# A change to a kernel

A Trainium2 kernel in raw Bass for eight cores. Each change is traced through the code before it is run; then its result is given, and at the end why.

## The inputs

From the reference program:

~~~python
kernel_name = 'mk_vit_tower_d1_tok_img256_r4_ca8fe8'
~~~

The reference program's inputs, by name, type and shape, before any split over the cores:

~~~text
x: float32 [16, 1, 224, 224]
L0_tok_W: float32 [64, 64]
L0_tok_b: float32 [64]
L0_attn_Wk: float32 [64, 64]
L0_attn_Wq: float32 [64, 64]
L0_attn_Wv: float32 [64, 64]
L0_attn_Wlr: float32 [64, 1]
L0_attn_blr: float32 [1]
L0_attn_Ws: float32 [2, 64, 64]
L0_attn_bs: float32 [2, 64]
L0_ffn_ln1_w: float32 [64]
L0_ffn_ln2_w: float32 [64]
L0_ffn_wq: float32 [64, 64]
L0_ffn_wk: float32 [32, 64]
L0_ffn_wv: float32 [32, 64]
L0_ffn_wo: float32 [64, 64]
L0_ffn_router_w: float32 [8, 64]
L0_ffn_w1: float32 [8, 170, 64]
L0_ffn_w2: float32 [8, 64, 170]
L0_ffn_w3: float32 [8, 170, 64]
~~~

## The kernel

This version passes the check below. Parts that the changes do not touch are left out, as marked.

~~~python
from contextlib import ExitStack
import numpy as np
import concourse.bass as bass
from concourse import mybir
F32 = mybir.dt.float32
F32R = mybir.dt.float32r
BF16 = mybir.dt.bfloat16
ALU = mybir.AluOpType
ACT = mybir.ActivationFunctionType
AX = mybir.AxisListType
IMAGES = 16
CORES = 8
OWN = IMAGES // CORES
SIDE = 28
TOK = SIDE * SIDE
TP = 112
NT = TOK // TP
D = 64
PATCH = 8
NH, NKV, HD = 4, 2, 16
QK = (NH + NKV) * HD
NE, HID = 8, 170
PAIRS = NE // 2
MAIN = 128
TAIL = HID - MAIN
TAIL_W = 64 + TAIL
PAIR_W = 2 * MAIN + TAIL_W
CHUNKS = [(0, 4), (4, 7)]
HALF = IMAGES * TOK // 2
WIDE = 512
GROUP_W = [WIDE] * (HALF // WIDE) + [HALF % WIDE]
GROUPS = len(GROUP_W)
GROUP_AT = [sum(GROUP_W[:g]) for g in range(GROUPS)]
CHUNK = 128
BANK = 512
def key_chunks(qt):
    keys, n = (qt + 1) * TP, -(-(qt + 1) * TP // BANK)
    return [(k * keys // n, (k + 1) * keys // n) for k in range(n)]
FILLS = sum(len(key_chunks(qt)) for qt in range(NT)) * NH
LEAST = 256
LR, WD, MAX_ALR, EPS_ADAM = 0.001, 0.01, 0.1, 1e-8
EPS_LN, EPS_RMS, EPS_TOP = 1e-5, 1e-6, 1e-9
NEG = -1e30
Q_ROWS = 128
C_ID = 0
C_MEAN = C_ID + 128
C_LESS0 = C_MEAN + 128
C_HALF = C_LESS0 + D
C_FIRST = C_HALF + NT
C_MASK = C_FIRST
C_SELH = C_MASK + TP
C_SELL = C_SELH + 3 * 128
C_PAIR = C_SELL + 3 * 128
C_DEN = C_PAIR + PAIRS * 128
C_FOLD = C_DEN + 128
C_LOW64 = C_FOLD + 64
C_LOW32 = C_LOW64 + 1
C_MAXROW = C_LOW32 + 1
C_RANK = C_MAXROW + NH
C_ALL = C_RANK + NT * NE
F_TOK, F_KV, F_W1, F_W1T, F_KT, F_COLS = 0, D, 3 * D, 4 * D, 5 * D, 7 * D
F_BTOK, F_B0, F_B1, F_BLR, F_WLR = range(F_COLS, F_COLS + 5)
F_ALL = F_COLS + 5
def shape_constants():
    c = np.zeros((128, C_ALL), np.float32)
    c[:, C_ID:C_ID + 128] = np.eye(128)
    c[:TP, C_MASK:C_MASK + TP] = np.triu(np.full((TP, TP), NEG), 1)
    for out in range(3):
        for r in range(128):
            part, d = (r % 64) // 16, r % 16
            src = (out * 2 + r // 64) * HD + d
            low = part % 2 if out < 2 else part // 2
            c[src, (C_SELL if low else C_SELH) + out * 128 + r] = 1
    for p in range(PAIRS):
        for r in range(128):
            e = 2 * p + r // 64
            c[e, C_PAIR + p * 128 + r] = 1
            c[32 + e, C_PAIR + p * 128 + r] = 1
    for r in range(128):
        c[32 * (r // 32) + HD, C_DEN + r] = 1
    c[:, C_FOLD:C_FOLD + 64] = np.concatenate([np.eye(64), np.eye(64)])
    c[64:, C_LOW64] = -1
    c[32:64, C_LOW32] = -1
    for h in range(NH):
        c[64 + h, C_MAXROW + h] = -1
    c[:, C_RANK:C_RANK + NT * NE] = np.tile(np.arange(NE, 0, -1), NT)
    c[:, C_HALF:C_HALF + NT] = -0.5
    c[:64, C_MEAN:C_MEAN + 64] = 1 / D
    c[64:, C_MEAN + 64:C_MEAN + 128] = 1 / D
    for f in range(1, D):
        c[f, C_LESS0 + f] = 1
        c[0, C_LESS0 + f] = -1
    inv = 1.0 / 10000.0 ** (np.arange(0, HD, 2, dtype=np.float32) / HD)
    freqs = np.outer(np.arange(TOK, dtype=np.float32), inv)
    emb = np.concatenate([freqs, freqs], -1)
    sign = np.where(np.arange(HD) < HD // 2, -1, 1).astype(np.float32)
    cos = np.tile(np.cos(emb).T, (NH + NKV, 1))
    sin = np.tile((np.sin(emb) * sign).T, (NH + NKV, 1))
    return c, np.stack([cos, sin], 1).astype(np.float32)
class Steps:
    def __init__(self, eng, sem):
        self.eng, self.sem, self.start, self.n, self.base = eng, sem, 0, 0, 0
    def round(self, i, per, done=0):
        self.n, self.base = done, self.start + i * per
    def link(self, ins):
        self.n += 1
        ins.then_inc(self.sem, 1)
        self.eng.wait_ge(self.sem, self.base + self.n)
def vit_block(nc, A):
    ctx = ExitStack()
    with ctx:
        def sb(name, shape, dt=F32):
            return ctx.enter_context(nc.sbuf_tensor(name, shape, dt))
        def sem(name):
            return ctx.enter_context(nc.semaphore(name))
        con = sb("con", [128, C_ALL])
        rope = sb("rope", [QK, 2, TOK])
        sel = sb("sel", [128, 6, 128], F32R)
        selp = sb("selp", [40, PAIRS, 128], F32R)
        idb = sb("idb", [TP, TP], BF16)
        maskb = sb("maskb", [TP, TP], BF16)
        ident = con[:, C_ID:C_ID + 128]
        tokw = sb("tokw", [128, D])
        ws = sb("ws", [128, 2, D + 1])
        nws = sb("nws", [128, 2, D + 1])
        wq_pair = sb("wq_pair", [128, 128])
        centre = sb("centre", [128, D])
        ln_bias = sb("ln_bias", [128, 2])
        NV = NKV * HD
        NA = 2 * QK
        NB = NE
        araw = sb("araw", [128, NA + NV])
        attnw = sb("attnw", [128, NA + NV])
        rraw = sb("rraw", [128, NB])
        wr = sb("wr", [128, 2 * NB], F32R)
        lnw = sb("lnw", [128, 2])
# ... lines 137 to 156 left out
        kx = each("kx", [Q_ROWS, NKV, TOK], F32R)
# ... lines 158 to 164 left out
        def first(name, shape):
            return first_room.enter_context(nc.sbuf_tensor(name, shape, F32))
        wide = lambda name: first(name, [128, WIDE])
# ... lines 168 to 188 left out
        h2, x2 = each("h2", rows), each("x2", rows)
        qx = each("qx", [Q_ROWS, NH, TOK], F32R)
        pv = sb("pv", [128, TOK])
        yn = sb("yn", [128, TOK])
        sq2 = sb("sq2", rows)
        xd2 = sb("xd2", [TP, NT, 2, D])
        xm = each("xm", [128, TOK], F32R)
        xmh = sb("xmh", [128, TOK], F32R)
        wth = xmh[0:40, :]
        early_room = ExitStack()
        def early(name, shape, dt=F32):
            return early_room.enter_context(nc.sbuf_tensor(name, shape, dt))
        early_each = lambda name, shape: [early(f"{name}_{i}", shape) for i in range(OWN)]
        both = lambda name: early(name, [128, TOK])
        queries, silu_1, silu_2, recall_1, recall_2 = [both(n) for n in ("queries", "silu_1", "silu_2", "recall_1", "recall_2")]
        with_1 = both("with_1")
        xc, xsq, xa, xln = [both(n) for n in ("xc", "xsq", "xa", "xln")]
        rs_a, rs_ln = both("rs_a"), both("rs_ln")
        qkh, qkl = [[early(f"{n}_{i}", [QK, TOK], F32R) for i in range(OWN)] for n in ("qkh", "qkl")]
        qk = early_each("qk", [QK, TOK])
        qk_sin = [yn[0:QK, :], pv[0:QK, :]]
        early_room.close()
        pt = sb("pt", [128, 2, NH, TOK])
        bw = sb("bw", [128, 2, 448])
        su = sb("su", [128, 2, 448])
        hh = sb("hh", [128, 2, 3, 448])
        zz = sb("zz", [128, 2, 448])
        zacc = sb("zacc", [128, TOK])
        P = ctx.enter_context(nc.psum_tensor("P", [128, 8, BANK], F32))
        B_DZ, B_Z1, B_KMV, B_Z2, B_DA, B_XS = 0, 2, 3, 4, 5, 6
        GRAD_AT = BANK // 2
        flat = P[:, :, :].rearrange("p b n -> p (b n)")
        def tiles(b):
            return P[0:TP, b, 0:NT * D].rearrange("p (t f) -> p t f", f=D)
        def tok_cols(c):
            t0, t1 = CHUNKS[c]
            return slice(t0 * TP, t1 * TP)
        def width(c):
            return (CHUNKS[c][1] - CHUNKS[c][0]) * TP
        def in_turn(order, **stages):
            for name in order:
                next(stages[name], None)
            for stage in stages.values():
                for _ in stage:
                    pass
        def fold_out(end, c, t):
            return P[0:TP, 2 + t, 0:D] if end else P[0:TP, c, t * D:(t + 1) * D]
        def second_pass(recall, memory, prepare, residual, maxima, shift, scores, after, route, spread, experts, finish):
            in_turn(MEMORY_TURN, o=recall(), m=memory(), p=prepare(0), q=prepare(1), d=residual(), x=maxima(0))
            in_turn(SCORE_TURN, u=shift(0), s=scores(0), x=maxima(1), t=shift(1))
            in_turn(SCORE_TURN2, s=scores(1), a=after(0), r=route(0), w=spread(0))
            in_turn(EXPERT_TURN, e=experts(0), a=after(1), r=route(1), v=spread(1))
            in_turn(EXPERT_TURN2, e=experts(1), f=finish(0), g=finish(1))
        signals = {
            "loaded": "each of FIRST_LOADS has landed",
            "own_in": "the patch weights and this core's own patches have landed",
            **{f"patch_in{k}": f"sync: part {k} of all images' patches has landed" for k in range(PATCH_LOADS)},
            "later_loaded": "each of LATER_LOADS has landed",
            "pool_set": "Pool: one memset done (Pool's own order)",
            "first_set": "Pool: the memsets that the first stage reads are done",
            "set_done": "Pool: the remaining memsets are done",
            "dve_steps": "DVE: one step of a chain of dependent DVE instructions done",
            "bias_ps": "PE: mean of the patch bias",
            "fold_w_ps": "PE: both layers' weights folded with the key projection",
            "less0_ps": "PE: Wk with feature 0's row taken off the others",
            "centre_ready": "DVE: centred patch weights and bias",
            "fw_ready": "DVE: the folded first-pass weights",
            "masks_ready": "DVE: selection, identity and causal mask copies",
            "high_parts": "ACT: high part of weight block n (SPLIT)",
            "weights_split": "DVE: low part of weight block n (SPLIT)",
            "hc_ps": "PE: centred tokens of group g",
            "hsq_ready": "ACT: their squares",
            "var_ps": "PE: variance of each token, on every feature's row",
            "log_ready": "ACT: ln(variance + eps)",
            "rs1_ready": "ACT: 1 / standard deviation",
            "x1f_ready": "DVE: normalised tokens, over the group's patches",
            "own_ps": "PE: own image's tokens, token-major",
            "own_saved": "ACT: the same in SBUF",
            "own_var": "DVE: their variance",
            "own_rstd": "Pool: their 1 / standard deviation",
            "own_ready": "DVE: own image's normalised tokens",
            "xt_ps": "PE: both own images' normalised tokens, feature-major",
            "xt_saved": "ACT, then DVE: one chunk of them in SBUF",
            "z1_ps": "PE: layer 1's pre-activation",
            "early_ps": "PE: the tokens' part of layer 2's pre-activation (odd counts), of the error (even counts)",
            "kmv_ps": "PE: keys - values + silu of layer 1",
            "z2_ps": "PE: layer 2's pre-activation",
# ... lines 276 to 365 left out
        S = {name: sem(name) for name in signals}
# ... lines 367 to 378 left out
        SP = [{name: sem(f"{name}_{i}") for name in in_prepare} for i in range(OWN)]
        RING = [[0, 1, 2, 3], [4, 5]]
        AFTER_BANK = [4, 0]
        DEN_BANK = [4, 6]
        def qk_bank(i, c):
            return 4 * i + (0 if c else 2)
        def spread_bank(i, o):
            return 4 * i + (2 if o == 1 else 0)
        OWN_FROM = 4
        OWN_BANK = [4 + (OWN_FROM + 2 + i) % 4 for i in range(OWN)]
        SHIFT_BANK = [6, 4]
        SPREAD_BANK = [4, 0]
        XT_BANK = B_DZ
        H_BANK = [B_Z2, B_KMV]
        QUERY_BANK = [B_Z1, 1]
        H2_BANK = 6
        BIAS_BANK = 7
        XC_BANK, LAYER1_BANK, LAYER2_BANK, VAR_BANK = 0, 4, 2, 4
        REST_BANK = 6
        def spread_rows(eng, copy, i, o, c):
            dst, first, b = kx[i] if o == 2 else qx[i], 0 if o == 2 else 2 * o, spread_bank(i, o) + c
            eng.wait_ge(SP[i][f"spread{c}_ps"], o + 1)
            copy(dst[0:64, first, tok_cols(c)], P[0:64, b, 0:width(c)])
            copy(dst[0:64, first + 1, tok_cols(c)],
                 P[64:128, b, 0:width(c)]).then_inc(SP[i][f"rows{c}_ready"], 1)
        block = ctx.enter_context(nc.Block())
        D_AFTER, D_ROUTER = 2, 23
        SPLIT = [(rraw[:], wr[:, 0:NB], wr[:, NB:], 1)]
# ... lines 407 to 409 left out
        FIRST_LOADS = ((fraw[:], A["fw"]), (con[:, 0:C_FIRST], A["con"][:, 0:C_FIRST]), (ws[:], A["ws"]))
        LATER_LOADS = ((con[:, C_FIRST:], A["con"][:, C_FIRST:]), (rope[:], A["rope"]), (wq_pair[:], A["wq"]),
# ... lines 412 to 433 left out
        def _(pool):
# ... lines 435 to 446 left out
            pool.drain().then_inc(S["set_done"], 1)
            pool.wait_ge(S["loaded"], 16 * len(FIRST_LOADS))
            half = con[0:TP, C_HALF:C_HALF + NT]
            for i in range(OWN):
# ... lines 451 to 453 left out
            def rstd(stats, asked, given, count):
                pool.wait_ge(asked, count)
                nc.gpsimd.tensor_tensor(stats[:, 3, :], stats[:, 2, :], half, ALU.pow).then_inc(given, 1)
                pool.wait_ge(given, count)
            def recall():
                pool.wait_ge(S["nws_ready"], 1)
                for k in range(OWN):
                    nc.gpsimd.memset(qx[k][64:, :, :].bitcast(F32), 0.0).then_inc(S["qx_zero"], 1)
                yield
            def memory():
                yield
            def prepare(i):
                yield
            def residual():
                pool.wait_ge(S["qx_zero"], OWN)
                pool.wait_ge(S["smax_read"], 1)
                for c in range(2):
                    cols = tok_cols(c)
                    pool.wait_ge(S["xc_saved"], c + 1)
                    pool.wait_ge(S["xrs_ready"], 2 + c + 1)
                    if c:
                        pool.wait_ge(S["xln_ready"], c)
                    nc.gpsimd.tensor_tensor(xln[:, cols], xc[:, cols], rs_ln[:, cols], ALU.mult).then_inc(S["xln_ready"], 1)
                pool.wait_ge(S["xln_ready"], 2)
                yield
            def maxima(i):
                yield
            def shift(i):
                yield
            def scores(i):
                for n, (kb, q0, q1) in enumerate(PIECES):
                    if n:
                        yield
                    if q0 == kb * TP:
                        for hp in range(2):
                            pool.wait_ge(S["exp_done"], i * 22 + 2 * n + hp + 1)
                            d = pt[0:TP, kb % 2, 2 * hp:2 * hp + 2, kb * TP:(kb + 1) * TP]
                            nc.gpsimd.affine_select(out=d, in_=d, compare_op=ALU.is_ge, fill=0.0, base=0,
                                                    pattern=[[0, 2], [1, TP]], channel_multiplier=-1
                                                    ).then_inc(S["diag_done"], 1)
                    yield
            def after(i):
                for k in range(2):
                    yield
                rstd(st2, S["var_post"], S["rstd_post"], i + 1)
                yield
            def route(i):
                yield
            def spread(i):
                yield
            def finish(i):
                yield
            def experts(j):
                for n in range(27):
                    if n % 3 == 2 and n > 2:
# ... lines 509 to 519 left out
                        ins = nc.gpsimd.tensor_tensor(zacc[:, cols], before, zz[:, g % 2, 0:w], ALU.add)
                        ins.then_inc(S["z_added"], 2 if p == 1 else 1)
                        pool.wait_ge(S["z_added"], 8 * j + g + 1)
                    yield
            second_pass(recall, memory, prepare, residual, maxima, shift, scores, after, route, spread, experts, finish)
        @block.tensor
        def _(pe):
            mm = nc.tensor.matmul
            def transposes(src, rows, b, ready):
                for c, (t0, t1) in enumerate(CHUNKS):
                    for t in range(t0, t1):
                        last = nc.tensor.transpose(P[0:rows, b + c, (t - t0) * TP:(t - t0 + 1) * TP],
                                                   src(t), ident[0:TP, 0:TP])
                    last.then_inc(ready, 1)
            pe.wait_ge(S["loaded"], 16 * len(FIRST_LOADS))
            pe.wait_ge(S["first_set"], 1)
            mm(P[:, 4, 0:1], con[:, C_MEAN:C_MEAN + 128], fraw[:, F_BTOK:F_BTOK + 1],
# ... lines 537 to 542 left out
            def tiled(b, lhs, rhs, ready):
                for t in range(NT):
                    last = mm(P[0:TP, b, t * D:(t + 1) * D], lhs(t), rhs, start=True, stop=True)
                last.then_inc(ready, 1)
            def own_tokens(i):
                pe.wait_ge(S["own_in"], 32)
                if OWN_FROM + i >= 2:
                    pe.wait_ge(S["log_ready"], OWN_FROM + i - 1)
                tiled(OWN_BANK[i], lambda t: own[:, i * TOK + t * TP:i * TOK + (t + 1) * TP], tokw[:], S["own_ps"])
            def same_half(bank, weights, moving, g, first, last):
                for r in halves:
                    ins = mm(P[r, bank, 0:GROUP_W[g]], weights(r), moving[r, :], start=first, stop=last)
                return ins
            def other_half(bank, weights, moving, g, first, last):
                for k, r in enumerate(halves):
                    ins = mm(P[halves[1 - k], bank, 0:GROUP_W[g]], weights[r, :], moving[r, :], start=first, stop=last)
                return ins
            def centred(g):
                for k in range(PATCH_LOADS):
                    if load_columns(k)[0] == GROUP_AT[g]:
                        pe.wait_ge(S[f"patch_in{k}"], 16)
                if g >= 4:
                    pe.wait_ge(S["x1f_ready"], g - 3)
                other_half(g % 4, w_tok, x1f[:, cols_of(g)], g, True, True).then_inc(S["hc_ps"], 1)
            def variances(g):
                pe.wait_ge(S["hsq_ready"], g + 1)
                if OWN_FROM + 2 <= g < OWN_FROM + 2 + OWN:
                    pe.wait_ge(S["own_saved"], g - OWN_FROM - 1)
                if g >= 4:
                    pe.wait_ge(S["log_ready"], g - 3)
                same_half(4 + g % 4, lambda r: con[r, C_MEAN + r.start:C_MEAN + r.stop], hsq[g % 2][:, 0:GROUP_W[g]], g, True,
                          True).then_inc(S["var_ps"], 1)
# ... lines 575 to 584 left out
            def to_rows(src, g, banks, at, weights, turned_back):
                for j in range(GROUP_W[g] // CHUNK):
                    for k, r in enumerate(halves):
                        for c in halves:
                            tok = slice(j * CHUNK + c.start, j * CHUNK + c.stop)
                            last = mm(P[c, banks[k], at + j * D:at + (j + 1) * D], src[r, tok], weights(r),
                                      start=True, stop=True)
                last.then_inc(S[turned_back], 1)
            def gradient(g):
                pe.wait_ge(S["dz_saved"], 2 * g + 2)
                pe.wait_ge(S["xs_saved"], 2 * g + 2)
                n = 2 * GROUP_W[g] // CHUNK
                for t in range(n):
                    for c in halves:
                        for k, r in enumerate(halves):
                            last = mm(P[c, B_DZ + 1 - k, GRAD_AT:GRAD_AT + 2 * D], xs_rows[g % 2][r, t, c],
                                      dz_rows[r, t, :], start=t == 0, stop=t == n - 1)
                last.then_inc(S["grad_ps"], 1)
# ... lines 603 to 606 left out
            for g in range(GROUPS + 1):
# ... lines 608 to 619 left out
                if g < GROUPS:
                    other_half(B_Z2, w_kw1, x, g, True, False).then_inc(S["early_ps"], 1)
                if g >= 1:
                    same_half(B_DA, lambda r: w_w1t[r, :], dz2f[:, 0:GROUP_W[g - 1]], g - 1, True,
# ... lines 624 to 633 left out
                if g < GROUPS:
# ... lines 635 to 638 left out
                    pe.wait_ge(S["curve1"], 3 * g + 1)
                    other_half(B_KMV, w_kmv, x, g, True, False).then_inc(S["early_ps"], 1)
                    pe.wait_ge(S["early_ps"], 2 * g + 1)
                    same_half(B_Z2, lambda r: w_w1[r, :], s1, g, False, True).then_inc(S["z2_ps"], 1)
                    if g >= 1:
                        pe.wait_ge(S["xs_saved"], 2 * g)
# ... lines 645 to 655 left out
                if g < GROUPS:
                    pe.wait_ge(S["early_ps"], 2 * g + 2)
                    same_half(B_KMV, own_half, s1, g, False, True).then_inc(S["kmv_ps"], 1)
                if g >= 1:
                    gradient(g - 1)
# ... lines 661 to 670 left out
            last.then_inc(S["gfold_ps"], 1)
            pe.wait_ge(S["later_loaded"], 16 * len(LATER_LOADS))
            def by_image(bank, weights, moving, c, first=True, last=True):
                for r in halves:
                    ins = mm(P[r, bank, 0:width(c)], weights(r), moving[r, tok_cols(c)], start=first, stop=last)
                return ins
# ... lines 677 to 679 left out
            def recall():
                pe.wait_ge(S["nws_ready"], 1)
                pe.wait_ge(S["h_saved"], 2)
                for c in range(2):
                    pe.wait_ge(S["q_saved"], c + 1)
                    by_image(LAYER1_BANK + c, lambda r: nws[r, 0, 0:D], queries, c).then_inc(S["recall1_ps"], 1)
                for c in range(2):
                    pe.wait_ge(S["a1_ready"], c + 1)
                    by_image(LAYER2_BANK + c, lambda r: nws[r, 1, 0:D], recall_1, c).then_inc(S["recall2_ps"], 1)
                yield
            def memory():
# ... lines 691 to 693 left out
                for c, (t0, t1) in enumerate(CHUNKS):
# ... lines 695 to 698 left out
                    pe.wait_ge(S["xsq_ready"], c + 1)
                    by_image(VAR_BANK + c, lambda r: con[r, C_MEAN + r.start:C_MEAN + r.stop], xsq, c).then_inc(S["xvar_ps"], 1)
                yield
                pe.wait_ge(S["attnw_ready"], 1)
# ... lines 703 to 716 left out
            def turned(src):
                return lambda t: src[:, t, :, :].rearrange("p a f -> p (a f)")
            def prepare(i):
                b = 4 * i
                S = SP[i]
                if not i:
                    pe.wait_ge(weights_split, len(SPLIT))
                pe.wait_ge(S["rope_read"], 1)
                for t in range(NT):
# ... lines 726 to 731 left out
                for o in range(3):
                    for c in range(2):
# ... lines 734 to 740 left out
                        bank = spread_bank(i, o) + c
                        mm(P[:, bank, 0:width(c)], sel[0:QK, o, :], qkh[i][:, tok_cols(c)], start=True, stop=False)
                        mm(P[:, bank, 0:width(c)], sel[0:QK, 3 + o, :], qkl[i][:, tok_cols(c)], start=False,
                           stop=True).then_inc(S[f"spread{c}_ps"], 1)
                    yield
            def residual():
                for c, (t0, t1) in enumerate(CHUNKS):
                    pe.wait_ge(SP[1][f"rows{c}_ready"], 2)
                    pe.wait_ge(S["xln_ready"], c + 1)
                    for t in range(t0, t1):
                        last = nc.tensor.transpose(P[0:TP, REST_BANK + c, (t - t0) * 128:(t - t0 + 1) * 128],
                                                   xln[:, t * TP:(t + 1) * TP], ident)
                    last.then_inc(S["rest_ps"], 1)
                yield
            def maxima(i):
                pe.wait_ge(S["qx_zero"], OWN)
                if i:
                    for c in range(2):
                        pe.wait_ge(SP[1][f"rows{c}_ready"], 3)
                pe.wait_ge(S["masks_ready"], 1)
                pe.wait_ge(SP[i]["rows0_ready"], 3)
                pe.wait_ge(SP[i]["rows1_ready"], 3)
                ring, f = RING[i], 0
                for qt in range(NT):
                    for h in range(NH):
                        for k0, k1 in key_chunks(qt):
                            if f >= len(ring):
                                pe.wait_ge(S["smax_read"], FILLS * i + f + 1 - len(ring))
                            wide = max(k1 - k0, LEAST)
                            diag = max(k0, qt * TP)
                            o = ring[f % len(ring)] * BANK - k0
                            last = mm(flat[0:TP, o + k0:o + k0 + wide], qx[i][:, h, qt * TP:(qt + 1) * TP],
                                      kx[i][:, h // 2, k0:k0 + wide], start=True, stop=diag >= k1)
                            if diag < k1:
                                last = mm(flat[0:TP, o + diag:o + k1], idb[:],
                                          maskb[:, diag - qt * TP:k1 - qt * TP], start=False, stop=True)
                            last.then_inc(S["smax_ps"], 1)
                            f += 1
                            yield
            def shift(i):
                pe.wait_ge(S["max_ready"], i + 1)
                if not i:
                    pe.wait_ge(S["rest_saved"], 2 * OWN)
                for c, (t0, t1) in enumerate(CHUNKS):
                    for t in range(t0, t1):
                        last = mm(P[64:96, SHIFT_BANK[i] + c, (t - t0) * TP:(t - t0 + 1) * TP], mx[i][:, t, :],
                                  ident[0:TP, 0:TP], start=True, stop=True)
                    last.then_inc(S["mxt_ps"], 1)
                yield
            def scores(i):
                if i:
# ... lines 792 to 806 left out
                def values(n):
                    kb, q0, q1 = PIECES[n]
                    pe.wait_ge(S["exp_done"], 22 * i + 2 * n + 2)
                    if q0 == kb * TP:
                        pe.wait_ge(S["diag_done"], 14 * i + 2 * kb + 2)
                    c = q0 >= 448
                    for h in range(NH):
                        last = mm(P[32 * h:32 * h + 32, 6 + c, q0 - 448 * c:q1 - 448 * c], v1[i][:, kb, h // 2, :],
                                  pt[0:TP, kb % 2, h, q0:q1], start=(kb == 0), stop=(kb == (6 if c else 3)))
                    last.then_inc(S["pv_ps"], 1)
# ... lines 817 to 841 left out
            def route(i):
                b = AFTER_BANK[i]
                pe.wait_ge(S["xd2_ready"], i + 1)
                transposes(turned(xd2), 128, b, S["xd2_ps"])
                yield
                pe.wait_ge(S["xm_ready"], 2 * i + 2)
                for t in range(NT):
                    last = mm(P[0:TP, b, t * 2 * NE:(t + 1) * 2 * NE], xm[i][:, t * TP:(t + 1) * TP], wr[:],
                              start=True, stop=True)
                last.then_inc(S["logit_ps"], 1)
                yield
            def spread(i):
                pe.wait_ge(S["wt_ready"], i + 1)
                transposes(lambda t: wt[:, t, :], 40, SPREAD_BANK[i], S["wt_ps"])
                yield
# ... lines 857 to 906 left out
            def finish(j):
                for c, (t0, t1) in enumerate(CHUNKS):
                    end = (j, c) == LAST_GROUP[:2]
                    pe.wait_ge(S["z_added"], 8 * j + 4 * c + (3 if end else 4))
                    if j:
                        pe.wait_ge(S["out_ready"], c + 1)
# ... lines 913 to 926 left out
        def _(act):
            copy = lambda out, in_: nc.scalar.activation(out, in_, ACT.Copy)
            def evacuate(dst, rows, b, ps, ready, i, per, n, S=S):
                for c in range(2):
                    act.wait_ge(S[ps], i * per + n + c)
                    copy(dst[0:rows, tok_cols(c)], P[0:rows, b + c, 0:width(c)]).then_inc(S[ready], 1)
            nc.scalar.preload_act_table_set("natural_log_exp_and_others")
            def own_saved(i):
                act.wait_ge(S["own_ps"], i + 1)
                copy(h_of[i], tiles(OWN_BANK[i])).then_inc(S["own_saved"], 1)
            def curve(dst, bank, func, bias, scale, w):
                return nc.scalar.activation(dst[:, 0:w], P[:, bank, 0:w], func, bias=bias, scale=scale)
            def row_tiles(at, w):
                return P[:, B_XS:B_XS + 2, at:at + w // 2].rearrange("p h (j f) -> p h j f", f=D)
            def rows_saved(dst, first, at, w, n, skip=0):
                act.wait_ge(S["xs_turned"], n)
                m = w // CHUNK
                rows = dst[:, 0:2 * m, first + skip:first + D].rearrange("p (h j) f -> p h j f", h=2)
                copy(rows, row_tiles(at, w)[:, :, :, skip:]).then_inc(S["xs_saved"], 1)
            def squares(g):
                act.wait_ge(S["hc_ps"], g + 1)
                curve(hsq[g % 2], g % 4, ACT.Square, bias_tok[:], 1.0, GROUP_W[g]).then_inc(S["hsq_ready"], 1)
            def high_part(n):
                raw, high, low, ln = SPLIT[n]
                nc.scalar.activation(high, raw, ACT.Copy, scale=lnw[:, ln:ln + 1]).then_inc(S["high_parts"], 1)
# ... lines 952 to 967 left out
            def layer1(g):
                w, k = GROUP_W[g], g % 2
                act.wait_ge(S["z1_ps"], g + 1)
                curve(si1[k], B_Z1, ACT.Silu, b_0, 1.0, w).then_inc(S["curve1"], 1)
                if g >= 1:
                    act.wait_ge(S["slope1"], g)
                curve(t1, B_Z1, ACT.Tanh, half_bias[:, 0:1], 0.5, w).then_inc(S["curve1"], 1)
                act.wait_ge(S["curve1"], 3 * g + 1)
                nc.scalar.activation(si1m[:, 0:w], si1[k][:, 0:w], ACT.Copy, bias=-1.0).then_inc(S["curve1"], 1)
            layer1(0)
            for g in range(GROUPS):
# ... lines 979 to 990 left out
                if g == 1:
                    act.wait_ge(S["later_loaded"], 16 * len(LATER_LOADS))
                    nc.scalar.activation(attnw[:], araw[:], ACT.Copy, scale=lnw[:, 0:1]).then_inc(S["attnw_ready"], 1)
                if 2 <= g <= len(SPLIT) + 1:
# ... lines 995 to 1020 left out
                def logs(c, dst, which, scale):
                    act.wait_ge(S["xvar_ps"], c + 1)
                    nc.scalar.activation(dst[:, tok_cols(c)], P[:, VAR_BANK + c, 0:width(c)], ACT.Ln, bias=ln_bias[:, which:which + 1],
                                         scale=scale).then_inc(S["xlog_ready"], 1)
                def inverse_roots(c, dst, n):
                    act.wait_ge(S["xlog_ready"], n)
                    nc.scalar.activation(dst[:, tok_cols(c)], dst[:, tok_cols(c)], ACT.Exp, scale=-0.5).then_inc(S["xrs_ready"], 1)
# ... lines 1028 to 1039 left out
            def prepare(i):
                if i:
                    yield
                for c in range(2):
                    act.wait_ge(SP[i]["rope_done"], c + 1)
                    copy(qkh[i][:, tok_cols(c)], qk[i][:, tok_cols(c)]).then_inc(SP[i]["qkh_ready"], 1)
                    if not i:
                        yield
# ... lines 1048 to 1057 left out
            def residual():
                for c, (t0, t1) in enumerate(CHUNKS):
                    act.wait_ge(S["rest_ps"], c + 1)
                    src = P[0:TP, REST_BANK + c, 0:(t1 - t0) * 128].rearrange("p (t i f) -> p t i f", i=OWN, f=D)
                    for i in range(OWN):
                        copy(x2[i][:, t0:t1, :], src[:, :, i, :]).then_inc(S["rest_saved"], 1)
                yield
            def maxima(i):
                yield
            def shift(i):
                act.wait_ge(S["mxt_ps"], 2 * i + 1)
                for h in range(NH):
                    nc.scalar.activation(qx[i][64:96, h, tok_cols(0)], P[64:96, SHIFT_BANK[i], 0:width(0)], ACT.Copy,
                                         scale=con[64:96, C_MAXROW + h:C_MAXROW + h + 1]
                                         ).then_inc(S["mrow_act"], 1)
                yield
# ... lines 1074 to 1093 left out
            def after(i):
                for c in range(2):
                    cols = tok_cols(c)
                    act.wait_ge(S["den_ps"], 2 * i + c + 1)
                    nc.scalar.activation(yn[:, cols], P[:, DEN_BANK[i] + c, 0:width(c)], ACT.Ln).then_inc(S["den_log"], 1)
                    act.wait_ge(S["den_log"], 2 * i + c + 1)
                    nc.scalar.activation(yn[:, cols], yn[:, cols], ACT.Exp, scale=-1.0).then_inc(S["rden_ready"], 1)
                yield
            def route(i):
                if i:
                    act.wait_ge(S["wts_ready"], 2 * i)
                evacuate(xmh, 128, AFTER_BANK[i], "xd2_ps", "xmh_ready", i, 2, 1)
                yield
                act.wait_ge(S["logit_read"], i + 1)
                nc.scalar.activation(rt[:, 1, :, :], rt[:, 0, :, :], ACT.Exp).then_inc(S["exp_r"], 1)
                yield
            def spread(i):
                evacuate(wth, 40, SPREAD_BANK[i], "wt_ps", "wth_ready", i, 2, 1)
                yield
            def finish(i):
                yield
# ... lines 1115 to 1134 left out
        def _(dve):
            V = nc.vector
            chain = Steps(dve, S["dve_steps"])
            link = chain.link
            def over_tiles(s, n=D):
                return s.unsqueeze(2).broadcast_to([TP, NT, n])
            def variance(src, centre, var, link, st, sq, xc=None):
                if centre:
                    link(V.reduce_sum(st[:, 0, :], src, axis=AX.X))
                    link(V.scalar_tensor_tensor(xc, over_tiles(st[:, 0, :]), -1.0 / D, src, ALU.mult, ALU.add))
                    src = xc
                link(V.tensor_tensor(sq, src, src, ALU.mult))
                link(V.reduce_sum(st[:, 5, :], sq, axis=AX.X))
                V.tensor_scalar(st[:, 2, :], st[:, 5, :], 1.0 / D, EPS_LN if centre else EPS_RMS, ALU.mult,
                                ALU.add).then_inc(var, 1)
            dve.wait_ge(S["loaded"], 16 * len(FIRST_LOADS))
            dve.wait_ge(S["first_set"], 1)
            link(V.reduce_sum(fmean[:], fraw[:, F_TOK:F_TOK + D], axis=AX.X))
# ... lines 1153 to 1169 left out
            for half in range(2):
                V.tensor_copy(wk_less0[D:2 * D, half * D:(half + 1) * D], con[D:2 * D, C_ID + D:C_ID + 2 * D])
            for r in halves:
                V.tensor_tensor(centre[r, :], ident[r, r], con[r, C_MEAN + r.start:C_MEAN + r.stop], ALU.subtract)
            def low_part(n):
                raw, high, low, ln = SPLIT[n]
                dve.wait_ge(S["high_parts"], n + 1)
                V.scalar_tensor_tensor(low, raw, lnw[:, ln:ln + 1], high.bitcast(F32), ALU.mult,
                                       ALU.subtract).then_inc(S["weights_split"], 1)
            for g in range(GROUPS):
                if g in OWN_AT:
                    i = OWN_AT.index(g)
                    dve.wait_ge(S["own_saved"], i + 1)
                    variance(h_of[i], True, S["own_var"], link, st[i], own_sq[i][:], own_mid[i][:])
                dve.wait_ge(S["rs1_ready"], g + 1)
                V.scalar_tensor_tensor(x1f[:, cols_of(g)], P[:, g % 4, 0:GROUP_W[g]], bias_tok[:],
                                       rs1[g % 2][:, 0:GROUP_W[g]], ALU.add, ALU.mult).then_inc(S["x1f_ready"], 1)
            for i in range(OWN):
                dve.wait_ge(S["own_rstd"], i + 1)
                V.tensor_tensor(x1_of[i], own_mid[i][:], over_tiles(st[i][:, 3, :]), ALU.mult).then_inc(S["own_ready"], 1)
            dve.wait_ge(S["later_loaded"], 16 * len(LATER_LOADS))
            dve.wait_ge(S["set_done"], 1)
            V.tensor_copy(sel[:], con[:, C_SELH:C_SELH + 768].rearrange("p (o r) -> p o r", o=6))
            V.tensor_copy(selp[:], con[0:40, C_PAIR:C_PAIR + PAIRS * 128].rearrange("p (o r) -> p o r", o=PAIRS))
            V.tensor_copy(idb[:], con[0:TP, C_ID:C_ID + TP])
            V.tensor_copy(maskb[:], con[0:TP, C_MASK:C_MASK + TP]).then_inc(S["masks_ready"], 1)
            def before_first(g):
                w = GROUP_W[g]
                dve.wait_ge(S["da_ps"], g + 1)
                V.tensor_tensor(dsum[:, 0:w], P[:, B_DA, 0:w], error[:, 0:w], ALU.add).then_inc(S["dsum_ready"], 1)
                dve.wait_ge(S["slope1"], g + 1)
                dve.wait_ge(S["dsum_ready"], g + 1)
                V.scalar_tensor_tensor(dz1f[:, 0:w], u1[g % 2][:, 0:w], -2.0, dsum[:, 0:w], ALU.add,
                                       ALU.mult).then_inc(S["dz1_ready"], 1)
            def slope1(g):
                w, k = GROUP_W[g], g % 2
                dve.wait_ge(S["curve1"], 3 * g + 3)
                V.scalar_tensor_tensor(u1[k][:, 0:w], t1[:, 0:w], -1.0, si1m[:, 0:w], ALU.add,
                                       ALU.mult).then_inc(S["slope1"], 1)
            def add_gradient(g):
                dve.wait_ge(S["grad_ps"], g + 1)
                src = P[:, B_DZ:B_DZ + 2, GRAD_AT:GRAD_AT + 2 * D]
                if g:
                    dve.wait_ge(S["grad_added"], g)
                    ins = V.tensor_tensor(gparts[:], gparts[:], src, ALU.add)
                else:
                    ins = V.tensor_copy(gparts[:], src)
                ins.then_inc(S["grad_added"], 1)
            def weighted_rows(g, first, n):
                dve.wait_ge(S["dz_turned"], n)
                dve.wait_ge(S["alr_ready"], g + 1)
                if g >= 1:
                    dve.wait_ge(S["grad_ps"], g)
                w, t = GROUP_W[g], 2 * GROUP_AT[g] // CHUNK
                m = w // CHUNK
                src = P[:, B_DZ:B_DZ + 2, 0:w // 2].rearrange("p h (j f) -> p h j f", f=D)
                rates = alr_rows[:, t:t + 2 * m].rearrange("p (h j) -> p h j", h=2).unsqueeze(3).broadcast_to([128, 2, m, D])
                dst = dz_rows[:, 0:2 * m, first:first + D].rearrange("p (h j) f -> p h j f", h=2)
                V.scalar_tensor_tensor(dst, rates, 1.0, src, ALU.add, ALU.mult).then_inc(S["dz_saved"], 1)
            for g in range(GROUPS):
                w, k = GROUP_W[g], g % 2
# ... lines 1231 to 1238 left out
                dve.wait_ge(S["curve2"], 3 * g + 1)
                V.tensor_tensor(error[:, 0:w], P[:, B_KMV, 0:w], si2[:, 0:w], ALU.add).then_inc(S["kmv_used"], 1)
                dve.wait_ge(S["curve2"], 3 * g + 3)
                V.scalar_tensor_tensor(u2[:, 0:w], t2[:, 0:w], -1.0, si2m[:, 0:w], ALU.add,
# ... lines 1243 to 1260 left out
            dve.wait_ge(S["grad_added"], GROUPS)
            V.tensor_tensor(gsum[:], gparts[:, 0, :], gparts[:, 1, :], ALU.add).then_inc(S["gsum_ready"], 1)
            dve.wait_ge(S["gfold_ps"], 1)
            link(V.tensor_scalar(gacc[:, :, 0:D], P[:, B_DA:B_DA + 2, 0:D], -MAX_ALR / (2 * D), None, ALU.mult))
# ... lines 1265 to 1271 left out
            def twice(dup, src, stats, ready, at=3):
                V.tensor_tensor(dup[:], src.unsqueeze(2).broadcast_to([TP, NT, 2, D]),
                                stats[:, at, :].unsqueeze(2).unsqueeze(3).broadcast_to([TP, NT, 2, D]),
                                ALU.mult).then_inc(ready, 1)
            def low_parts(dst, high, low, b, given, ready, i, S=S):
                r = dst.shape[0]
                for c in range(2):
                    dve.wait_ge(S[given], 2 * i + c + 1)
                    V.scalar_tensor_tensor(dst[:, tok_cols(c)], high[:, tok_cols(c)].bitcast(F32),
                                           con[0:r, low:low + 1], P[0:r, b + c, 0:width(c)], ALU.mult,
                                           ALU.add).then_inc(S[ready], 1)
            post = Steps(dve, S["post_steps"])
            router = Steps(dve, S["route_steps"])
            def recall():
                for c in range(2):
                    cols = tok_cols(c)
                    dve.wait_ge(S["q_saved"], c + 1)
                    dve.wait_ge(S["recall_silu1"], c + 1)
                    V.tensor_tensor(recall_1[:, cols], silu_1[:, cols], queries[:, cols], ALU.add).then_inc(S["a1_ready"], 1)
                dve.wait_ge(S["h_saved"], 2)
                for c in range(2):
                    cols = tok_cols(c)
                    dve.wait_ge(S["a1_ready"], c + 1)
                    V.tensor_tensor(with_1[:, cols], recall_1[:, cols], h_own[:, cols], ALU.add).then_inc(S["with_1"], 1)
                for c in range(2):
                    cols = tok_cols(c)
                    dve.wait_ge(S["with_1"], c + 1)
                    dve.wait_ge(S["recall_silu2"], c + 1)
                    V.tensor_tensor(recall_2[:, cols], with_1[:, cols], silu_2[:, cols], ALU.add).then_inc(S["recalled"], 1)
                yield
            def memory():
                for c, (t0, t1) in enumerate(CHUNKS):
                    dve.wait_ge(S["h2_ps"], c + 1)
                    src = P[0:TP, H2_BANK + c, 0:(t1 - t0) * 128].rearrange("p (t i f) -> p t i f", i=OWN, f=D)
                    for i in range(OWN):
                        V.tensor_copy(h2[i][:, t0:t1, :], src[:, :, i, :]).then_inc(S["h2_saved"], 1)
                for c in range(2):
                    cols = tok_cols(c)
                    dve.wait_ge(S["xc_ps"], c + 1)
                    dve.wait_ge(S["xrs_ready"], c + 1)
                    V.tensor_tensor(xa[:, cols], P[:, XC_BANK + c, 0:width(c)], rs_a[:, cols], ALU.mult).then_inc(S["xa_ready"], 1)
                yield
            def prepare(i):
                for c in range(2):
# ... lines 1316 to 1320 left out
                    dve.wait_ge(SP[i]["rope_read"], c + 1)
                    V.tensor_tensor(qk[i][:, cols], qk[i][:, cols], qk_sin[i][:, cols], ALU.add).then_inc(SP[i]["rope_done"], 1)
                    yield
                for c in range(2):
                    cols = tok_cols(c)
                    dve.wait_ge(SP[i]["qkh_ready"], c + 1)
                    V.tensor_tensor(qkl[i][:, cols], qk[i][:, cols], qkh[i][:, cols].bitcast(F32),
                                    ALU.subtract).then_inc(SP[i]["qkl_ready"], 1)
                yield
                for o in range(3):
                    if not i:
                        spread_rows(dve, V.tensor_copy, i, o, 1)
                    yield
            def residual():
                yield
            def maxima(i):
                f = 0
                for qt in range(NT):
                    for h in range(NH):
                        for k0, k1 in key_chunks(qt):
                            dve.wait_ge(S["smax_ps"], FILLS * i + f + 1)
                            o = RING[i][f % len(RING[i])] * BANK
                            part = mx2[i][:, qt - 4, h:h + 1] if k0 else mx[i][:, qt, h:h + 1]
                            V.reduce_max(part, flat[0:TP, o:o + k1 - k0], axis=AX.X).then_inc(S["smax_read"], 1)
                            f += 1
                            yield
                dve.wait_ge(S["smax_read"], FILLS * i + FILLS)
                V.tensor_tensor(mx[i][:, 4:NT, 0:NH], mx[i][:, 4:NT, 0:NH], mx2[i][:],
                                ALU.max).then_inc(S["max_ready"], 1)
            def scores(i):
                yield
            def shift(i):
                dve.wait_ge(S["mxt_ps"], 2 * i + 2)
                for h in range(NH):
                    V.tensor_scalar(qx[i][64:96, h, tok_cols(1)], P[64:96, SHIFT_BANK[i] + 1, 0:width(1)],
                                    con[64:96, C_MAXROW + h:C_MAXROW + h + 1], None,
                                    ALU.mult).then_inc(S["mrow_dve"], 1)
                yield
            rank = con[0:TP, C_RANK:C_RANK + NT * NE].rearrange("p (t e) -> p t e", e=NE)
            def after(i):
                b = AFTER_BANK[i]
# ... lines 1362 to 1369 left out
                dve.wait_ge(S["rest_saved"], 2 * OWN)
                V.tensor_tensor(x2[i][:], x2[i][:], tiles(b), ALU.add).then_inc(S["wo_used"], 1)
                dve.wait_ge(S["wo_used"], i + 1)
                yield
                variance(x2[i][:], False, S["var_post"], link, st2, sq2[:])
                V.tensor_tensor(h2[i][:], h2[i][:], x2[i][:], ALU.add).then_inc(S["rest_ready"], 1)
                yield
                dve.wait_ge(S["rstd_post"], i + 1)
# ... lines 1378 to 1419 left out
            def spread(i):
                low_parts(wts[i], wth, C_LOW32, SPREAD_BANK[i], "wth_ready", "wts_ready", i)
                yield
# ... lines 1423 to 1445 left out
            def finish(j):
                for c, (t0, t1) in enumerate(CHUNKS):
                    dve.wait_ge(S["rest_ready"], j + 1)
                    dve.wait_ge(S["fold_ps"], 2 * j + c + 1)
                    folded = P[0:TP, 2:2 + t1 - t0, 0:D] if (j, c) == LAST_GROUP[:2] else P[0:TP, c, 0:(t1 - t0) * D].rearrange("p (t f) -> p t f", f=D)
                    V.tensor_tensor(x2[j][:, t0:t1, :], h2[j][:, t0:t1, :], folded, ALU.add).then_inc(S["out_ready"], 1)
                    yield
            second_pass(recall, memory, prepare, residual, maxima, shift, scores, after, route, spread, experts, finish)
LOAD_FROM = [0, 1, 3, 6, 9, GROUPS]
PATCH_LOADS = len(LOAD_FROM) - 1
OWN_AT = (7, 10)
MEMORY_TURN = "omm" + "ppppqppq" + "xxxxq" * 4 + "x" * 6 + "d"
SCORE_TURN = "u" + "x" * 6 + "s" + "sxx" * 18 + "ssst"
SCORE_TURN2 = "sa" + "ssa" * 3 + "ssr" * 2 + "sr" * 8 + "sssw"
EXPERT_TURN = "ae" + "eea" * 3 + "eeer" * 2 + "er" * 7 + "eev"
EXPERT_TURN2 = "eeefef" + "e" * 15 + "g"
def load_columns(k):
    first, end = LOAD_FROM[k], LOAD_FROM[k + 1]
    return GROUP_AT[first], GROUP_AT[end - 1] + GROUP_W[end - 1]
def cols_of(g):
    return slice(GROUP_AT[g], GROUP_AT[g] + GROUP_W[g])
PIECES = [(kb, q0, q1) for kb in range(NT)
          for q0, q1 in (((kb * TP, 448), (448, TOK)) if kb < 4 else ((kb * TP, TOK),))]
LAST_GROUP = (OWN - 1, len(CHUNKS) - 1, PAIRS - 1)
def first_piece(kb):
    return next(n for n, p in enumerate(PIECES) if p[0] == kb)
# ... lines 1472 to 1504 left out
    con, rope = shape_constants()
# ... lines 1506 to 1514 left out
def kernel(**inputs):
# ... lines 1516 to 1521 left out
    aps = {k: nc.dram_tensor(f"in_{k}", v.shape, F32, kind="ExternalInput").ap() for k, v in arrays.items()}
    out = nc.dram_tensor("out_tokens", (OWN * TOK, D), F32, kind="ExternalOutput").ap()
# ... lines 1524 to 1530 left out
~~~

## The check

Each version is built for the chip and then run in the instruction-level simulator with its race detector on. The run must end, and the outputs must be finite and agree with the reference within bounds. A version can fail by a data race, a semaphore race, a deadlock, NaN or inf, wrong values, a read of memory that it has not written, or a refusal by the build. The simulator fills memory that was never written with NaN and refuses most reads of bytes that still belong to an earlier tile.

## Change 1, to the kernel above

~~~diff
--- before.py
+++ after.py
@@ -40,15 +40,16 @@
 LEAST = 256
 LR, WD, MAX_ALR, EPS_ADAM = 0.001, 0.01, 0.1, 1e-8
 EPS_LN, EPS_RMS, EPS_TOP = 1e-5, 1e-6, 1e-9
-NEG = -1e30
+NEG, LOWEST = -1e30, -3e38
 Q_ROWS = 128
+STRIP = 448
 C_ID = 0
 C_MEAN = C_ID + 128
 C_LESS0 = C_MEAN + 128
 C_HALF = C_LESS0 + D
 C_FIRST = C_HALF + NT
 C_MASK = C_FIRST
-C_SELH = C_MASK + TP
+C_SELH = C_MASK + STRIP
 C_SELL = C_SELH + 3 * 128
 C_PAIR = C_SELL + 3 * 128
 C_DEN = C_PAIR + PAIRS * 128
@@ -64,7 +65,7 @@
 def shape_constants():
     c = np.zeros((128, C_ALL), np.float32)
     c[:, C_ID:C_ID + 128] = np.eye(128)
-    c[:TP, C_MASK:C_MASK + TP] = np.triu(np.full((TP, TP), NEG), 1)
+    c[:TP, C_SELH - TP:C_SELH] = np.triu(np.full((TP, TP), NEG), 1)
     for out in range(3):
         for r in range(128):
             part, d = (r % 64) // 16, r % 16
@@ -117,8 +118,7 @@
         rope = sb("rope", [QK, 2, TOK])
         sel = sb("sel", [128, 6, 128], F32R)
         selp = sb("selp", [40, PAIRS, 128], F32R)
-        idb = sb("idb", [TP, TP], BF16)
-        maskb = sb("maskb", [TP, TP], BF16)
+        masked = sb("masked", [TP, 2, STRIP])
         ident = con[:, C_ID:C_ID + 128]
         tokw = sb("tokw", [128, D])
         ws = sb("ws", [128, 2, D + 1])
@@ -205,7 +205,7 @@
         xc, xsq, xa, xln = [both(n) for n in ("xc", "xsq", "xa", "xln")]
         rs_a, rs_ln = both("rs_a"), both("rs_ln")
         qkh, qkl = [[early(f"{n}_{i}", [QK, TOK], F32R) for i in range(OWN)] for n in ("qkh", "qkl")]
-        qk = early_each("qk", [QK, TOK])
+        qk = [silu_1[0:QK, :], silu_2[0:QK, :]]
         qk_sin = [yn[0:QK, :], pv[0:QK, :]]
         early_room.close()
         pt = sb("pt", [128, 2, NH, TOK])
@@ -253,7 +253,6 @@
             "less0_ps": "PE: Wk with feature 0's row taken off the others",
             "centre_ready": "DVE: centred patch weights and bias",
             "fw_ready": "DVE: the folded first-pass weights",
-            "masks_ready": "DVE: selection, identity and causal mask copies",
             "high_parts": "ACT: high part of weight block n (SPLIT)",
             "weights_split": "DVE: low part of weight block n (SPLIT)",
             "hc_ps": "PE: centred tokens of group g",
@@ -757,7 +756,6 @@
                 if i:
                     for c in range(2):
                         pe.wait_ge(SP[1][f"rows{c}_ready"], 3)
-                pe.wait_ge(S["masks_ready"], 1)
                 pe.wait_ge(SP[i]["rows0_ready"], 3)
                 pe.wait_ge(SP[i]["rows1_ready"], 3)
                 ring, f = RING[i], 0
@@ -767,13 +765,9 @@
                             if f >= len(ring):
                                 pe.wait_ge(S["smax_read"], FILLS * i + f + 1 - len(ring))
                             wide = max(k1 - k0, LEAST)
-                            diag = max(k0, qt * TP)
-                            o = ring[f % len(ring)] * BANK - k0
-                            last = mm(flat[0:TP, o + k0:o + k0 + wide], qx[i][:, h, qt * TP:(qt + 1) * TP],
-                                      kx[i][:, h // 2, k0:k0 + wide], start=True, stop=diag >= k1)
-                            if diag < k1:
-                                last = mm(flat[0:TP, o + diag:o + k1], idb[:],
-                                          maskb[:, diag - qt * TP:k1 - qt * TP], start=False, stop=True)
+                            o = ring[f % len(ring)] * BANK
+                            last = mm(flat[0:TP, o:o + wide], qx[i][:, h, qt * TP:(qt + 1) * TP],
+                                      kx[i][:, h // 2, k0:k0 + wide], start=True, stop=True)
                             last.then_inc(S["smax_ps"], 1)
                             f += 1
                             yield
@@ -1191,8 +1185,6 @@
             dve.wait_ge(S["set_done"], 1)
             V.tensor_copy(sel[:], con[:, C_SELH:C_SELH + 768].rearrange("p (o r) -> p o r", o=6))
             V.tensor_copy(selp[:], con[0:40, C_PAIR:C_PAIR + PAIRS * 128].rearrange("p (o r) -> p o r", o=PAIRS))
-            V.tensor_copy(idb[:], con[0:TP, C_ID:C_ID + TP])
-            V.tensor_copy(maskb[:], con[0:TP, C_MASK:C_MASK + TP]).then_inc(S["masks_ready"], 1)
             def before_first(g):
                 w = GROUP_W[g]
                 dve.wait_ge(S["da_ps"], g + 1)
@@ -1341,7 +1333,14 @@
                             dve.wait_ge(S["smax_ps"], FILLS * i + f + 1)
                             o = RING[i][f % len(RING[i])] * BANK
                             part = mx2[i][:, qt - 4, h:h + 1] if k0 else mx[i][:, qt, h:h + 1]
-                            V.reduce_max(part, flat[0:TP, o:o + k1 - k0], axis=AX.X).then_inc(S["smax_read"], 1)
+                            if k1 == (qt + 1) * TP:
+                                if FILLS * i + f >= 2:
+                                    dve.wait_ge(S["smax_read"], FILLS * i + f - 1)
+                                V.tensor_tensor_reduce(masked[:, f % 2, 0:k1 - k0], flat[0:TP, o:o + k1 - k0],
+                                                       con[0:TP, C_SELH - (k1 - k0):C_SELH], 1.0, LOWEST, ALU.add, ALU.max,
+                                                       accum_out=part).then_inc(S["smax_read"], 1)
+                            else:
+                                V.reduce_max(part, flat[0:TP, o:o + k1 - k0], axis=AX.X).then_inc(S["smax_read"], 1)
                             f += 1
                             yield
                 dve.wait_ge(S["smax_read"], FILLS * i + FILLS)
~~~

### Trace

1. The hunks in order.
- Constants: `LOWEST = -3e38`, `STRIP = 448`. `C_SELH` moves from `C_MASK + 112` to `C_MASK + 448`.
- `shape_constants`: the triangle goes to columns `C_SELH - TP:C_SELH`; the 336 before it stay zero.
- Buffers: `idb` and `maskb` go, `masked` [112, 2, 448] fp32 comes.
- `qk` becomes rows 0:96 of `silu_1` and `silu_2`.
- The signal `masks_ready` goes, with its PE wait and DVE increment.
- PE `maxima`: one matmul per fill, no mask matmul.
- DVE: the two mask copies go.
- DVE `maxima`: the chunk holding the diagonal uses `tensor_tensor_reduce` with `masked[:, f % 2]`, behind a wait on `smax_read`; other chunks keep `reduce_max`.

2. Mask geometry. `key_chunks(qt)`: qt 0 to 3 give one chunk of 112, 224, 336, 448 keys. qt 4 gives (0,280),(280,560); qt 5 (0,336),(336,672); qt 6 (0,392),(392,784). The test `k1 == (qt + 1) * TP` picks the last chunk. Its operand is `con[0:TP, C_SELH - (k1 - k0):C_SELH]`. The widest is 448, exactly STRIP, starting at C_MASK, so `C_HALF` columns are not touched. Does the diagonal block always lie wholly in that last chunk? For qt 4 it is 448..560, in (280,560); qt 5 560..672, in (336,672); qt 6 672..784, in (392,784). It is always the last 112 columns, and the first chunks (ends 280, 336, 392) need no mask. `triu(..., 1)` puts NEG where key column exceeds query row. The old product `idb` transposed times `maskb` was the same matrix.

3. Other readers of `con`. `sel` copies `C_SELH` to +768, which is SELH and SELL as before, since all later offsets derive from `C_SELH`. The load `con[:, C_FIRST:]` takes the larger array from `shape_constants`, and DVE waits `later_loaded` before reading any of it. The zero strip is real zero from `np.zeros`.

4. PE fill. Old destination: `o + k0` with `o = ring*512 - k0`, so `ring*512`; new `o = ring*512`. Same bank. `wide = max(k1 - k0, 256)`, at most 448, inside one bank. The last `kx` slice is 392:784; the padded qt 0 slice is 0:256. `start=True, stop=True` overwrites. DVE reads only `k1 - k0` columns, all written. One `smax_ps` increment per fill stays, attached to the matmul.

5. The new DVE instruction. in0 is PSUM, in1 SBUF, so there is one tensor from PSUM, as the Trainium skill's PSUM page allows. The output and `part` are in SBUF, and all shapes are [112, k1-k0] with a [112,1] accumulator. With 1.0 as scale and LOWEST as the start of the max, each result is max(score + mask). Every row has at least one unmasked key in the diagonal block, so the value is the causal maximum. -3e38 fits fp32, and -1e30 plus a score is finite. Can the argument order be wrong? Scale, scalar, op0, op1 is the reading that fits; the printed code has no second use to compare.

6. Reuse of `masked`. FILLS = (4*1 + 3*2)*4 = 40. Image 0, f=0 and 1: no wait, slots 0 and 1. f=2: wait 1, meaning fill 0, the last user of slot 0, is done. f=16 (qt 4, h 0, first chunk) is a plain reduce; f=17 waits 16, covering fills 0..15, and slot 1 was last written by fill 15. f=39 waits 38, covering fill 37 of slot 1. Image 1, f=0: wait 39, covering fill 38, slot 0; f=1: wait 40, covering fill 39. f=39: wait 78, covering global fill 77. Since FILLS is even, parity carries over. Only DVE increments `smax_read`, once per fill, and each wait names earlier fills of its own queue. No cycle, and no other increment can meet it.

7. Do the partial maxima still get combined safely? `part` names separate columns of `mx` and `mx2`. The closing `tensor_tensor` waits `FILLS*i + FILLS` before reading both. PE's reuse of a bank waits `FILLS*i + f + 1 - len(ring)`, so it cannot write a bank DVE still reads; RING [4,5] at image 1 works the same.

8. What went with `masks_ready`. It ordered four DVE copies before PE's maxima. `idb` and `maskb` are gone. `sel` is read by PE in `prepare(0)`, which precedes maxima in `MEMORY_TURN`, so that wait never guarded its first read. Is the read still guarded? It uses `qkh[i]`, made by ACT after `rope_done`, which a later DVE instruction increments. The skill's PSUM page states that the VectorE queue is strict FIFO, and the old increment on the fourth copy leaned on the same property for the first two. `selp` belongs to the expert routing, behind many later DVE increments such as `smax_read`, on which PE waits in maxima. The exact lines that read it are left out.

9. `qk[0]` on `silu_1`, `qk[1]` on `silu_2`. Who last reads the silu values? DVE: `recall_1 = silu_1 + queries`, then `recall_2 = with_1 + silu_2`, incrementing `a1_ready` and `recalled`. The first write of `qk` is in or near DVE `prepare`, lines partly left out. It needs projections of `xa`, made by DVE in `memory` after `recall`. In DVE order both silu reads come first, and `xa` in turn depends on the recalled result through `xc_ps`, `xsq`, `xvar_ps` and `xrs_ready`. ACT's silu writes precede `recall_silu1` and `recall_silu2`, on which DVE waited. The omitted recall lines show no other reader here, so the printed lines give no overlap.

10. The alias moves `qk` under `pt`. In slots of 3136 bytes, `silu_1` and `silu_2` are slots 1 and 2 of the early room; `pt` takes 25088 bytes, slots 0 to 7. Formerly `qk` was slots 16 and 17, past `zacc`, which ends at 49728. Can an exp of `scores(0)` overwrite head 1 or 2 of `pt` while `qk[1]` is still needed? Last readers: ACT's `copy(qkh[i], qk[i])` and DVE's subtract, which waits `qkh_ready` and gives `qkl_ready`. Both belong to `prepare`. `MEMORY_TURN` drains q before x, so DVE issues `max_ready` after both subtracts. PE `shift(0)` waits `max_ready` 1, the shift rows depend on that, and the score exps come later. DVE's FIFO plus that chain orders subtract before exp; ACT's copies precede on its own queue and by `qkh_ready`. This closes.

11. Type and indexing: `qk[i][:, cols]` on an AP slice works as for `qk_sin`, which is already `yn[0:QK, :]`. Both are fp32 and start at partition 0.

12. Space. Persistent buffers grow by 1344 (`con`) + 3584 (`masked`) - 448 = 4480 bytes. The early room shrinks from 18*3136 = 56448 to 16*3136 = 50176, still above `zacc`'s end. If the early room sets the peak, the total falls by 1792. If the first room sets it, it rises by 4480; its size is partly left out, so the total cannot be formed. First-room and early offsets relative to their common base are unchanged for surviving buffers, so no new overlap there.

13. Weighing. No certain fault was found. The riskiest new access is `qk[1]` in memory that `pt` reuses, closed by `pe.wait_ge(S["max_ready"], i + 1)` after the DVE subtracts; next is `masked`, closed by the wait `FILLS * i + f - 1`. What remains is acceptance of `tensor_tensor_reduce` by the build, the first room's size, and hidden lines of `prepare`. The forecast is a pass.

Verdict before the run: it passes the check (chance of passing: 77 in 100).

### Result

The version passed the check. It also gave the right result on a Trainium2 chip.

## Why change 1 passed

A near version failed with a data race:

~~~text
RaceCondition: Single-core race (core 0)
WRITE(masked) without proper synchronization with prior op WRITE(masked) which is DVE instruction #214, but this WRITE is only synchronized with DVE instructions through #212.
Prior Instruction I-4248 : DVE TENSOR_TENSOR_REDUCE_ADD_MAX wait:S[smax_ps]>=1 out=[dt.float32@masked_set:[[896, 112], [1, 112]], dt.float32@mx_0_set:[[224, 112], [1, 1]]] in=[dt.float32@P_set:[[4096, 112], [1, 112]], dt.float32@con_set+663:[[2309, 112], [1, 112]], -300000000000000000000000000000000000000, 1] isa_opcode=174 verify=True op_name=TENSOR_TENSOR_REDUCE_ADD_MAX rd1_en=True subdim=0 shape=CustomDveShape.TTSS imm2=0.0 row=1 perf_max=0 stateful=False 
[cut]
~~~

From that version to this one:

~~~diff
--- before.py
+++ after.py
@@ -1335,4 +1335,6 @@
                             part = mx2[i][:, qt - 4, h:h + 1] if k0 else mx[i][:, qt, h:h + 1]
                             if k1 == (qt + 1) * TP:
+                                if FILLS * i + f >= 2:
+                                    dve.wait_ge(S["smax_read"], FILLS * i + f - 1)
                                 V.tensor_tensor_reduce(masked[:, f % 2, 0:k1 - k0], flat[0:TP, o:o + k1 - k0],
                                                        con[0:TP, C_SELH - (k1 - k0):C_SELH], 1.0, LOWEST, ALU.add, ALU.max,
~~~

The place where it could most easily have broken is `masked`, a scratch with two slots that every diagonal chunk's `tensor_tensor_reduce` writes through `masked[:, f % 2, 0:k1 - k0]`. DVE's queue order does not make two such writes safe for the detector. `dve.wait_ge(S["smax_read"], FILLS * i + f - 1)` does: fill 2 waits for count 1 (fill 0 complete), fill 4 for count 3 (fill 2 complete).

The near version lacks only this wait and its guard. Its message names a WRITE of `masked` not synchronized with an earlier WRITE, a DVE TENSOR_TENSOR_REDUCE with `wait:S[smax_ps]>=1`, which is fill 0 of image 0. The later writer is not named; likely it is fill 2. For image 0 the PE ring of four does not help: fill 4 on PE waits for `smax_read` 1, which covers fill 0 but not fill 2. That queue order alone does not synchronize these two DVE writes of `masked` comes from the message; the Trainium skill's VectorE page also says that the DRAIN after every DVE op is not a data-visibility fence.

The values hold because the last chunk always ends in the diagonal block, and the window ending at `C_SELH` puts the triangle on exactly those 112 columns. `qk` may lie on `silu_1` and `silu_2` as far as the printed chains show.

The trace in hindsight. Step 6 decided it: it found the two slots and the wait that orders their reuse. One detail there is false: "f=0: wait 39, covering fill 38, slot 0". Fill 38 is the first chunk of a pair and runs `reduce_max`, so it never writes `masked`; the last writer of slot 0 in image 0 is fill 14. The wait for 39 covers it too. Step 2's "the same matrix" is also slightly loose: `maskb` was BF16, so the old product held -1e30 rounded to that type, while the new operand holds it in fp32; both mask the same entries. Step 13 ranks `qk[1]` above `masked`, while the near version's run shows `masked` failing. Steps 8, 9 and 12 rested partly on left-out lines, and step 5 guessed the argument order. The pass settles that the build accepts `tensor_tensor_reduce`, that the space suffices and that the simulator finds no race over `qk`; the correct run on the chip is reported separately.

To carry over. When a fused reduce gains a scratch output that rotates over two slots on one engine, check that a wait or an explicit drain orders each write after the completion of the slot's previous writer; a producer's deeper ring need not supply that order.
